# A change to a kernel

A Trainium2 kernel in raw Bass. Each change is traced through the code before it is run; then its result is given, and at the end why.

## The inputs

From the reference program:

~~~python
kernel_name = 'mk_conv_preact_d2_conv_nhwc256_r2_291665'
_drawn_inputs = setup_inputs
def setup_inputs(seed: int=0):
    np.random.seed(seed)
    _w = jnp.asarray
    def _rec_inputs():
        import jax
        import jax.numpy as jnp
        _gk = jax.random.key(seed)
        x = 7.22e-05 + 1 * jax.random.normal(jax.random.fold_in(_gk, 1), (32, 32, 32, 128), jnp.float32)
        return x
    x = _rec_inputs()
    def _L0_conv_setup():
        import jax, jax.numpy as jnp
        import numpy as np
        B, V, H, CIN, S = (32, 32, 32, 128, 128)
        key = jax.random.key(seed)
        k1, k2 = jax.random.split(key)
        x = jax.random.normal(k1, (B, V, H, CIN), dtype=jnp.float32)
        accumulators = jax.random.uniform(k2, (V, H, CIN, S), dtype=jnp.float32, minval=0.1, maxval=1.1)
        return {'x': x, 'accumulators': accumulators}
    _L0_conv_all = _L0_conv_setup()
    _L0_conv_in = {k: v for k, v in _L0_conv_all.items() if k in ('accumulators',)}
    del _L0_conv_all
    def _L1_conv_setup():
        import jax, jax.numpy as jnp
        import numpy as np
        NEG_SLOPE = 0.01
        LN_EPS = 1e-05
        L2_EPS = 1e-12
        key = jax.random.key(seed)
        ks = jax.random.split(key, 8)
        B, T, N, C = (16, 32, 32, 128)
        local_feat = jax.random.normal(ks[0], (B, T, N, C), dtype=jnp.float32)
        global_feat = jax.random.normal(ks[1], (B, C), dtype=jnp.float32)
        pos = jax.random.normal(ks[2], (B, T * N, 3), dtype=jnp.float32)
        adj_w = jax.random.normal(ks[3], (C, C), dtype=jnp.float32) * (1.0 / np.sqrt(C))
        affine_w = jax.random.normal(ks[4], (C, C), dtype=jnp.float32) * np.sqrt(2.0 / C)
        affine_b = jnp.zeros((C,), dtype=jnp.float32)
        ln_g = jnp.ones((C,), dtype=jnp.float32)
        ln_b = jnp.zeros((C,), dtype=jnp.float32)
        return {'local_feat': local_feat, 'global_feat': global_feat, 'pos': pos, 'adj_w': adj_w, 'affine_w': affine_w, 'affine_b': affine_b, 'ln_g': ln_g, 'ln_b': ln_b}
    _L1_conv_all = _L1_conv_setup()
    _L1_conv_in = {k: v for k, v in _L1_conv_all.items() if k in ('global_feat', 'pos', 'adj_w', 'affine_w', 'affine_b', 'ln_g', 'ln_b')}
    del _L1_conv_all
    return {'x': x, 'L0_conv_accumulators': _L0_conv_in['accumulators'], 'L1_conv_global_feat': _L1_conv_in['global_feat'], 'L1_conv_pos': _L1_conv_in['pos'], 'L1_conv_adj_w': _L1_conv_in['adj_w'], 'L1_conv_affine_w': _L1_conv_in['affine_w'], 'L1_conv_affine_b': _L1_conv_in['affine_b'], 'L1_conv_ln_g': _L1_conv_in['ln_g'], 'L1_conv_ln_b': _L1_conv_in['ln_b']}
def setup_inputs(seed=0):
    import zlib
    import numpy as np
    out = dict(_drawn_inputs(seed))
    spreads = {'L1_conv_affine_b': (0.0, 0.1), 'L1_conv_ln_g': (1.0, 0.2), 'L1_conv_ln_b': (0.0, 0.1)}
    factors = {}
    for name, (base, spread) in spreads.items():
        noise = np.random.default_rng([zlib.crc32(name.encode()), seed]).standard_normal(out[name].shape)
        drawn = base * np.exp(spread * noise) if base else spread * noise
        out[name] = jnp.asarray(drawn.astype(out[name].dtype))
    for name, factor in factors.items():
        out[name] = (out[name] * factor).astype(out[name].dtype)
    return out
~~~

## The kernel

This version passes the check below. Parts that the changes do not touch are left out, as marked.

~~~python
from contextlib import ExitStack
import concourse.bass as bass
import numpy as np
from concourse import mybir
F32 = mybir.dt.float32
F32R = mybir.dt.float32r
I32 = mybir.dt.int32
ALU = mybir.AluOpType
ACT = mybir.ActivationFunctionType
AX = mybir.AxisListType
P = 128
B = 32
NPOS = 1024
C = 128
G = 32
GC = C // G
Q = P // B
J = NPOS // Q
GN_EPS, LN_EPS, NORM_MIN, SLOPE, SHARP = 1e-5, 1e-5, 1e-12, 0.01, 5.0
CJ = 4
CW = CJ * C
NCH = J // CJ
WS = 4
ZS = 4
AHEAD = 3
U0 = 8
SP0 = 4
SP1 = NCH // U0
GPC = G // U0
TT = NPOS // P
HT = TT // 2
HW = HT * C
UN = 2 * TT
SB = 4
PB = 3
SLOT = [k % PB for k in range(UN - 1)] + [1]
SINCE = [next(d for d in range(1, UN) if SLOT[k - d] == SLOT[k]) for k in range(UN)]
LAG = 3
LIMIT = 64.0
def build(nc, x, acc, adj_w, aff_w, aff_b, ln_g, ln_b, stat_dram, out):
    ctx = ExitStack()
    with ctx:
        def sem(name):
            return ctx.enter_context(nc.semaphore(name))
        def sb(name, shape, dt=F32, c=ctx):
            return c.enter_context(nc.sbuf_tensor(name, shape, dt))
        X = sb("X", [P, J, C])
# ... lines 48 to 52 left out
        Whi = sb("Whi", [P, C], F32R)
        Wlo = sb("Wlo", [P, C], F32R)
        half_p = sb("half_p", [P, TT])
        half_n = sb("half_n", [P, G])
        MR = sb("MR", [P, 2, G])
        flag = sb("flag", [1, 1], I32)
        l0 = ExitStack()
        Wt = sb("Wt", [P, WS, Q, CJ, C], c=l0)
        Z = sb("Z", [P, ZS, CJ, C], c=l0)
        E = sb("E", [P, 2, CJ, C], c=l0)
        ET = sb("ET", [P, 2, CJ, C], c=l0)
        LP = sb("LP", [P, 2, CJ, C], c=l0)
        LS = sb("LS", [P, 2, CJ, C], c=l0)
        nmx = sb("nmx", [P, ZS, CJ], c=l0)
        st = sb("st", [P, SP1, G, 6], c=l0)
        dev = sb("dev", [P, G, SP1, 2], c=l0)
        gsum = sb("gsum", [P, G], c=l0)
        gvar = sb("gvar", [P, G], c=l0)
        col = sb("col", [P, 1], c=l0)
        mcol = sb("mcol", [P, 2], c=l0)
        ones = sb("ones", [P, B], c=l0)
        same_image = sb("same_image", [P, P], c=l0)
# ... lines 75 to 78 left out
        tok = sb("tok", [P, TT, C], c=l1)
# ... lines 80 to 82 left out
        uTh = sb("uTh", [P, 3, HW], F32R, l1)
# ... lines 84 to 89 left out
        hf = sb("hf", [P, HT, C], c=l1)
        OT = sb("OT", [P, HW], c=l1)
        Y = sb("Y", [P, 2, HT, C], c=l1)
        YQ = OT[:, :].rearrange("p (t c) -> p t c", c=C)
        mrb = sb("mrb", [P, 2, G], c=l1)
        n2 = sb("n2", [P, TT], c=l1)
        nrm = sb("nrm", [P, 2, TT], c=l1)
        junk = sb("junk", [P, 2, C], c=l1)
        rn = sb("rn", [P, TT], c=l1)
# ... lines 99 to 106 left out
        PS = ctx.enter_context(nc.psum_tensor("PS", [P, 8, 512], F32))
        TP = [PS[:, i, :] for i in (0, 1)]
        PP = [PS[:, i, :] for i in (2, 3)]
        SS = [PS[:, i, :] for i in (4, 5)]
        MISC = PS[:, 6, :]
        SL = [PS[:, i, :] for i in range(SB)]
        OO = [PS[:, i, :] for i in (4, 5)]
        WB = [PS[:, i, :] for i in (6, 7)]
# ... lines 115 to 118 left out
        s_ac = sem("s_ac")
# ... lines 120 to 125 left out
        s_st = sem("s_st")
        s_gs = sem("s_gs")
        s_gp = sem("s_gp")
        s_zc = sem("s_zc")
        s_z = sem("s_z")
        s_min = sem("s_min")
# ... lines 132 to 135 left out
        s_ln = sem("s_ln")
        s_lw = sem("s_lw")
        s_x1 = sem("s_x1")
        s_stout = sem("s_stout")
        s_mrb = sem("s_mrb")
        s_tok = sem("s_tok")
        s_free = sem("s_free")
        s_res = sem("s_res")
        s_out = [sem(f"s_out{i}") for i in (0, 1)]
        s_cent = sem("s_cent")
        s_gn = sem("s_gn")
# ... lines 147 to 149 left out
        s_rn = sem("s_rn")
        s_unit = sem("s_unit")
        s_T = sem("s_T")
# ... lines 153 to 157 left out
        s_uTl = sem("s_uTl")
# ... lines 159 to 185 left out
        g_tr = sem("g_tr")
        g_cp = sem("g_cp")
        g_av = sem("g_av")
        NST = 8
        NV = 5
        NCONST = 5 + 1 + 2 * Q - 1
        block = ctx.enter_context(nc.Block())
        out_v = out.rearrange("b (p t) c -> b p t c", t=TT)
        @block.sync
        def _(sp):
# ... lines 196 to 210 left out
            with sp.Fori(1, NCH // WS) as r:
                for slot in range(WS):
                    load_weights(r * WS + slot, slot, r * WS + slot - WS + 1, True)
            def gather(b):
                for q in range(Q):
                    r = q * B + b
                    sp.dma_start(tok[q * B:(q + 1) * B, :, :],
                                 X[r:r + 1, :, :].rearrange("o (p t) c -> o p (t c)", t=TT)).then_inc(s_tok, 16)
            def gather_stats(b):
                if b:
                    sp.wait_ge(s_gn, b)
                sp.dma_start(mrb[:, :, :], stat_dram[b:b + 1, :, :].broadcast_to([P, 2, G])).then_inc(s_mrb, 16)
            def gather_residual(b, e):
                if 2 * b + e:
                    sp.wait_ge(s_y4, 2 * b + e)
                for q in range(Q):
                    r = q * B + b
                    sp.dma_start(res[q * B:(q + 1) * B, :, :],
                                 X[r:r + 1, :, :].rearrange("o (p e t) c -> o p e (t c)", e=2, t=HT)[:, :, e, :])\
                        .then_inc(s_res, 16)
            def store(b, e):
                sp.wait_ge(s_y4, 2 * b + e + 1)
                sp.dma_start(out_v[b, :, e * HT:(e + 1) * HT, :], Y[:, e, :, :]).then_inc(s_out[e], 16)
            sp.wait_ge(s_x1, NCH)
            gather(0)
            gather_residual(0, 0)
            sp.wait_ge(s_gp, 2)
            sp.dma_start(stat_dram, MR[0:B, :, :]).then_inc(s_stout, 16)
            sp.wait_ge(s_stout, 16)
            gather_stats(0)
            sp.wait_ge(s_flag, 1)
            bounded = sp.value_load(flag[0:1, 0:1], min_val=0, max_val=1)
            with sp.If(bounded == 1):
                gather_stats(1)
                sp.wait_ge(s_T, 2)
                gather(1)
                for b in range(B):
                    if b + 2 < B:
                        gather_stats(b + 2)
# ... lines 250 to 257 left out
                gather_residual(B - 1, 1)
                store(B - 1, 1)
            with sp.Else():
                for b in range(B):
                    store(b, 0)
                    gather_residual(b, 1)
                    store(b, 1)
# ... lines 265 to 272 left out
        def _(pool):
# ... lines 274 to 281 left out
                n += 1
            assert n == NCONST
            def inverse_deviation(turn):
                pool.wait_ge(s_st, NST * (turn + 1))
                pool.tensor_tensor(MR[:, 1, :], gvar[:, :], half_n[:, :], ALU.pow).then_inc(s_gp, 1)
            def normalise(c, u, first):
                xc = X[:, bass.ds(c * CJ, CJ), :].rearrange("p j (g k) -> p j g k", k=GC)
                z = Z[:, u % ZS, :, :].rearrange("p j (g k) -> p j g k", k=GC)
                if not first:
                    pool.wait_ge(s_e, c - ZS + 1)
                pool.tensor_tensor(z, MR[:, 0, :].unsqueeze(1).unsqueeze(3).broadcast_to([P, CJ, G, GC]), xc,
                                   ALU.subtract).then_inc(s_zc, 1)
                pool.wait_ge(s_zc, c + 1)
                pool.tensor_tensor(z, z, MR[:, 1, :].unsqueeze(1).unsqueeze(3).broadcast_to([P, CJ, G, GC]),
                                   ALU.mult).then_inc(s_z, 1)
            inverse_deviation(0)
            pool.wait_ge(s_gp, 1)
            for c in range(ZS):
                normalise(c, c, True)
            with pool.Fori(1, NCH // ZS) as i:
                for u in range(ZS):
                    normalise(i * ZS + u, u, False)
            inverse_deviation(1)
            tok_g = tok[:, :, :].rearrange("p t (g k) -> p t g k", k=GC)
            def centre(b):
                t = tok_g
                pool.wait_ge(s_mrb, b * 16 + 16)
                pool.wait_ge(s_tok, b * (16 * Q) + 16 * Q)
                pool.tensor_tensor(t, t, mrb[:, 0, :].unsqueeze(1).unsqueeze(3).broadcast_to([P, TT, G, GC]),
                                   ALU.subtract).then_inc(s_cent, 1)
            def group_norm(b):
                t = tok_g
                pool.wait_ge(s_cent, b + 1)
                pool.tensor_tensor(t, t, mrb[:, 1, :].unsqueeze(1).unsqueeze(3).broadcast_to([P, TT, G, GC]),
                                   ALU.mult).then_inc(s_gn, 1)
            def root(b, s):
                pool.wait_ge(s_sqr, (b + 1) * TT)
                pool.tensor_tensor(nrm[:, s, :], n2[:, :], half_p[:, :], ALU.pow).then_inc(s_root, 1)
            def unit(b):
                pool.wait_ge(s_rn, b + 1)
                pool.tensor_tensor(tok[:, :, :], tok[:, :, :], rn[:, :].unsqueeze(2).broadcast_to([P, TT, C]),
                                   ALU.mult).then_inc(s_unit, 1)
            def squares(b, e):
                pool.wait_ge(s_last, b * 2 + (e + 1))
# ... lines 326 to 335 left out
                pool.wait_ge(s_res, (b * 2 + (e + 1)) * (16 * Q))
                pool.tensor_tensor(Y[:, e, :, :], Y[:, e, :, :], res[:, :, :], ALU.add).then_inc(s_y4, 1)
            def image(b, s, first=False, second=False, last=False, late=False):
                if not last:
                    unit(b + 1)
                if not (first or second):
                    add_residual(b - 2, 1)
                if not first:
                    squares(b - 1, 0)
                    inverse_sd(b - 1, 0)
                    add_beta(b - 1, 0)
                    add_residual(b - 1, 0)
                    squares(b - 1, 1)
                if not (last or late):
                    centre(b + 2)
                if not first:
                    inverse_sd(b - 1, 1)
                if not (last or late):
                    group_norm(b + 2)
                if not first:
                    add_beta(b - 1, 1)
                if not (last or late):
                    pool.wait_ge(s_h, b * 2 + 2)
                    root(b + 2, s)
            def attention():
                centre(0)
                group_norm(0)
                root(0, 0)
                unit(0)
                centre(1)
                group_norm(1)
                root(1, 1)
                image(0, 0, first=True)
                image(1, 1, second=True)
                with pool.Fori(1, B // 2 - 1) as i:
                    image(i * 2, 0)
                    image(i * 2 + 1, 1)
                image(B - 2, 0, late=True)
                image(B - 1, 1, last=True)
                add_residual(B - 2, 1)
                for e in (0, 1):
                    squares(B - 1, e)
                    inverse_sd(B - 1, e)
                    add_beta(B - 1, e)
                    add_residual(B - 1, e)
# ... lines 381 to 398 left out
        def _(act):
# ... lines 400 to 402 left out
            def exps(c, u):
                act.wait_ge(s_min, c + 1)
                for i in range(CJ):
                    last = act.activation(E[:, u % 2, i, :], Z[:, u % ZS, i, :], ACT.Exp,
                                          bias=nmx[:, u % ZS, i:i + 1], scale=-1.0)
                last.then_inc(s_e, 1)
            def logs(c, u, early=False):
                act.wait_ge(s_prod, c + 1)
                if early:
                    act.wait_ge(s_sq, 1)
                else:
                    act.wait_ge(s_x1, c - 1)
                act.activation(LP[:, u % 2, :, :], PP[u % 2].rearrange("p (i c) -> p i c", c=C), ACT.Ln)
                act.activation(LS[:, u % 2, :, :], SS[u % 2].rearrange("p (i c) -> p i c", c=C), ACT.Ln)\
                    .then_inc(s_ln, 1)
            def step(c, u, first=False, last=False):
# ... lines 419 to 433 left out
            for c in range(NCH - U0, NCH):
                step(c, c, last=c == NCH - 1)
            logs(NCH - 1, NCH - 1)
            def token_squares(b, tiles, first=False):
                act.wait_ge(s_gn, b + 1)
                if not first:
                    act.wait_ge(s_root, b)
                for t in tiles:
                    if t >= 2 or not first:
                        act.wait_ge(s_sqr, b * TT + (t - 1))
                    act.activation(junk[:, t % 2, :], tok[:, t, :], ACT.Square, accum_out=n2[:, t:t + 1])\
                        .then_inc(s_sqr, 1)
            def tokens_T(b, s, e, freed):
                act.wait_ge(s_T, b * 2 + (e + 1))
                if freed is not None:
                    act.wait_ge(*freed)
                act.activation(nT[:, e * HW:(e + 1) * HW], WB[e], ACT.Copy).then_inc(s_nT, 1)
                act.activation(nTh[:, s, e * HW:(e + 1) * HW], WB[e], ACT.Copy).then_inc(s_nTh, 1)
            def queries_T(b, s, e, freed=None):
                act.wait_ge(s_U, b * 2 + (e + 1))
                if freed is not None:
                    act.wait_ge(*freed)
                act.activation(uTh[:, e * (1 + s), :], WB[e], ACT.Copy).then_inc(s_uTh, 1)
# ... lines 457 to 473 left out
            def image(b, s, first=False, second=False, last=False, late=False):
                for k in range(UN):
                    unit_step(b, k, first)
                    if k == 3 and not last:
                        tokens_T(b + 1, 1 - s, 0, None if first else (s_log, b * UN))
                    if k == 4 and not first:
                        take_output(b - 1, 1, (s_av, b * UN))
                    if k == 6 and not first:
                        take_rows(b - 1, 1, first=second)
                    if k == 7 and not last:
                        queries_T(b + 1, 1 - s, 0, (s_log, b * UN + TT))
                    if k == 8 and not last:
                        tokens_T(b + 1, 1 - s, 1, None)
                    if k == 12:
                        take_output(b, 0, (s_av, b * UN + TT), first=first)
                    if k == 12 and not last:
                        queries_T(b + 1, 1 - s, 1)
                    if k == 15:
                        take_rows(b, 0, first=first)
                    if k in (13, 14) and not (last or late):
                        token_squares(b + 2, range(HT) if k == 13 else range(HT, TT))
            def prepare(b):
                for e in (0, 1):
                    tokens_T(b, 0, e, None)
                for e in (0, 1):
                    queries_T(b, 0, e)
            def attention():
                token_squares(0, range(TT), first=True)
                prepare(0)
                token_squares(1, range(TT))
                image(0, 0, first=True)
                image(1, 1, second=True)
                with act.Fori(1, B // 2 - 1) as i:
                    image(i * 2, 0)
                    image(i * 2 + 1, 1)
                image(B - 2, 0, late=True)
                image(B - 1, 1, last=True)
                take_output(B - 1, 1, (s_av, B * UN))
                take_rows(B - 1, 1)
# ... lines 513 to 540 left out
        def _(dve):
# ... lines 542 to 559 left out
            def piece_stats(m, pieces, groups):
                for g in groups:
                    last = dve.bn_stats(st[:, m, g, :] if isinstance(m, int) else st[:, bass.ds(m, 1), g, :],
                                        X[:, bass.ds(m * (J // pieces), J // pieces), g * GC:(g + 1) * GC])
                return last
            def statistics(turn, pieces):
                parts = st[:, 0:pieces, :, :].rearrange("p m g (e s) -> p g m e s", s=3)
                n = J // pieces * GC // 2
                d = dev[:, :, 0:pieces, :]
                at = NST * turn
                dve.wait_ge(s_bn, SP0 + SP1 * turn)
                dve.tensor_reduce(gsum[:, :], parts[:, :, :, :, 1], AX.XY, ALU.add).then_inc(s_st, 1)
                dve.wait_ge(s_gs, 2 * turn + 1)
                dve.tensor_scalar(MR[:, 0, :], MISC[:, 0:G], 1.0 / (2 * pieces * Q), None, ALU.mult).then_inc(s_st, 1)
                dve.wait_ge(s_st, at + 2)
                dve.tensor_tensor(d, parts[:, :, :, :, 1],
                                  MR[:, 0, :].unsqueeze(2).unsqueeze(3).broadcast_to([P, G, pieces, 2]),
                                  ALU.subtract).then_inc(s_st, 1)
                dve.wait_ge(s_st, at + 3)
                dve.tensor_tensor(d, d, d, ALU.mult).then_inc(s_st, 1)
                dve.wait_ge(s_st, at + 4)
                dve.tensor_reduce(gvar[:, :], d, AX.XY, ALU.add).then_inc(s_st, 1)
                dve.tensor_reduce(gsum[:, :], parts[:, :, :, :, 2], AX.XY, ALU.add).then_inc(s_st, 1)
                dve.wait_ge(s_st, at + 6)
                dve.scalar_tensor_tensor(out=gsum[:, :], in0=gvar[:, :], scalar=float(n), in1=gsum[:, :],
                                         op0=ALU.mult, op1=ALU.add).then_inc(s_st, 1)
                dve.wait_ge(s_gs, 2 * turn + 2)
                dve.tensor_scalar(gvar[:, :], MISC[:, G:2 * G], 1.0 / (NPOS * GC), GN_EPS, ALU.mult, ALU.add)\
                    .then_inc(s_st, 1)
            for m in range(SP0):
                dve.wait_ge(s_x[m], 16)
                piece_stats(m, SP0, range(G)).then_inc(s_bn, 1)
            statistics(0, SP0)
            def minima(c, u):
                dve.wait_ge(s_z, c + 1)
                dve.tensor_reduce(nmx[:, u % ZS, :], Z[:, u % ZS, :, :], AX.X, ALU.min).then_inc(s_min, 1)
            def result(c, u):
                dve.wait_ge(s_ln, c + 1)
                for i in range(CJ):
                    last = dve.scalar_tensor_tensor(out=LP[:, u % 2, i, :], in0=LP[:, u % 2, i, :],
                                                    scalar=nmx[:, u % ZS, i:i + 1], in1=LS[:, u % 2, i, :],
                                                    op0=ALU.subtract, op1=ALU.subtract)
                last.then_inc(s_lw, 1)
                dve.wait_ge(s_lw, c + 1)
                xc = X[:, bass.ds(c * CJ, CJ), :]
                dve.tensor_tensor(xc, LP[:, u % 2, :, :], xc, ALU.add).then_inc(s_x1, 1)
            for c in range(AHEAD):
                minima(c, c)
            def chunks(i, first=False, last=False):
                if not first:
                    dve.wait_ge(s_x1, i * U0)
                for u in range(U0):
                    if not (last and u + AHEAD >= U0):
                        minima(i * U0 + (u + AHEAD), u + AHEAD)
                    result(i * U0 + u, u)
                    if not first:
                        done = piece_stats(i - 1, SP1, range(u * GPC, (u + 1) * GPC))
                if not first:
                    done.then_inc(s_bn, 1)
            chunks(0, first=True)
            with dve.Fori(1, NCH // U0 - 1) as i:
                chunks(i)
            chunks(NCH // U0 - 1, last=True)
            dve.wait_ge(s_x1, NCH)
            piece_stats(SP1 - 1, SP1, range(G)).then_inc(s_bn, 1)
            statistics(1, SP1)
            def inverse_norms(b, s):
                dve.wait_ge(s_root, b + 1)
                dve.tensor_scalar(nrm[:, s, :], nrm[:, s, :], NORM_MIN, None, ALU.max).then_inc(s_nmax, 1)
                dve.wait_ge(s_nmax, b + 1)
                dve.reciprocal(rn[:, :], nrm[:, s, :]).then_inc(s_rn, 1)
            def tokens_lower(b, s, e):
                dve.wait_ge(s_nTh, b * 2 + (e + 1))
                dve.tensor_tensor(nTl[:, s, e * HW:(e + 1) * HW], WB[e],
                                  nTh[:, s, e * HW:(e + 1) * HW].bitcast(F32), ALU.subtract).then_inc(s_nTl, 1)
            def queries_lower(b, s, e):
                dve.wait_ge(s_uTh, b * 2 + (e + 1))
                dve.tensor_tensor(uTl[:, e * (1 + s), :], WB[e], uTh[:, e * (1 + s), :].bitcast(F32),
                                  ALU.subtract).then_inc(s_uTl, 1)
            def values(b, s, e, first=False):
                n = b * 2 + (e + 1)
                dve.wait_ge(s_H, n)
                if not first:
                    dve.wait_ge(s_hl, n - 1)
                for t in range(HT):
                    last = dve.scalar_tensor_tensor(out=hf[:, t, :], in0=WB[e][:, t * C:(t + 1) * C],
                                                    scalar=nrm[:, s, e * HT + t:e * HT + t + 1], in1=b1[:, :],
                                                    op0=ALU.mult, op1=ALU.add)
                last.then_inc(s_h, 1)
# ... lines 649 to 700 left out
            def image(b, s, first=False, last=False, late=False):
                for k in range(UN):
                    weights_lower(b, k)
                    if k == 0 and not first:
                        last_channel(b - 1, 0)
                    if k == 1 and not first:
                        values(b, s, 1)
# ... lines 708 to 737 left out
            def prepare(b, first):
                inverse_norms(b, 0)
                tokens_lower(b, 0, 0)
                tokens_lower(b, 0, 1)
                for e in (0, 1):
                    queries_lower(b, 0, e)
                    values(b, 0, e, first=first and e == 0)
                    values_parts(b, 0, e)
# ... lines 746 to 748 left out
                scale_rows(b, e)
                leaky(b, e)
            def attention():
                prepare(0, True)
                inverse_norms(1, 1)
                image(0, 0, first=True)
                image(1, 1)
                with dve.Fori(1, B // 2 - 1) as i:
                    image(i * 2, 0)
                    image(i * 2 + 1, 1)
                image(B - 2, 0, late=True)
                image(B - 1, 1, last=True)
                finish(B - 1, 0)
                finish(B - 1, 1)
# ... lines 763 to 784 left out
        def _(pe):
# ... lines 786 to 788 left out
            pe.wait_ge(s_sq, 1)
            pe.matmul(PP[1][0:B, 0:1], ones[:, :], col[:, :], start=True, stop=True).then_inc(s_norm, 1)
            def sum_quarters(turn):
                for h in (0, 1):
                    pe.wait_ge(s_st, NST * turn + (1, 7)[h])
                    pe.matmul(MISC[:, h * G:(h + 1) * G], same_image[:, :], gsum[:, :], start=True, stop=True)\
                        .then_inc(s_gs, 1)
            sum_quarters(0)
            def transposes(c, u, first=False):
# ... lines 798 to 817 left out
            def chunks(i, first=False, last=False):
                for u in range(U0):
                    if not (last and u == U0 - 1):
                        transposes(i * U0 + (u + 1), u + 1, first=first and u == 0)
                    products(i * U0 + u, u, i * (U0 // WS * 16) + (u // WS + 1) * 16, first=first and u < 2)
# ... lines 823 to 839 left out
            def queries(b, s, e):
                n = b * 2 + (e + 1)
                pe.wait_ge(s_nTl, n)
                pe.wait_ge(s_nT, n)
                h = slice(e * HW, (e + 1) * HW)
                three(WB[e], Whi[:, :], Wlo[:, :], nTh[:, s, h], nTl[:, s, h]).then_inc(s_U, 1)
            def values(b, e):
                n = b * 2 + (e + 1)
                pe.wait_ge(s_uTl, n)
                for t in range(HT):
                    k = e * HT + t
                    last = pe.matmul(WB[e][:, t * C:(t + 1) * C], nT[:, k * C:(k + 1) * C], Ac[:, :],
                                     start=True, stop=True)
                last.then_inc(s_H, 1)
# ... lines 854 to 859 left out
                last.then_inc(s_E, 1)
            def logits(b, s, k, first):
                e, m = divmod(k, TT)
                if not (first and k < SB):
                    pe.wait_ge(s_pl, b * UN + (k + 1 - SB))
                t, u = slice(m * C, (m + 1) * C), e * (1 + s)
                three(SL[k % SB], nTh[:, s, t], nTl[:, s, t], uTh[:, u, :], uTl[:, u, :]).then_inc(s_log, 1)
            def attend(b, s, k, first):
                e, m = divmod(k, TT)
                if m == 0 and not first:
                    pe.wait_ge(s_ot, b * 2 + (e - 1))
                if k == 0:
                    pe.wait_ge(s_hl, b * 2 + 1)
                if k == HT:
                    pe.wait_ge(s_hl, b * 2 + 2)
                pe.wait_ge(s_pl, b * UN + (k + 1))
                three(OO[e], hh[:, s, m, :], hl[:, s, m, :], Ph[:, SLOT[k], :], Pl[:, SLOT[k], :],
                      start=m == 0, stop=m == TT - 1).then_inc(s_av, 1)
            def image(b, s, first=False, last=False, late=False):
                for k in range(UN):
                    logits(b, s, k, first)
                    if k >= LAG:
                        attend(b, s, k - LAG, first)
                    elif not first:
                        attend(b - 1, 1 - s, UN + k - LAG, False)
                    if k == 0 and not first:
                        values(b, 1)
                    if k == 3 and not last:
                        transpose_tokens(b + 1, 0, (s_h, 1) if first else (s_y, b * 2 - 1))
                    if k == 6 and not first:
                        rows(b - 1, 1, (s_h, b * 2 + 2))
                    if k == 7 and not last:
                        queries(b + 1, 1 - s, 0)
                    if k == 8 and not last:
                        transpose_tokens(b + 1, 1, (s_h, 2) if first else (s_y, b * 2))
                    if k == 11 and not last:
                        values(b + 1, 0)
                    if k == 12 and not last:
                        queries(b + 1, 1 - s, 1)
                    if k == 15:
                        rows(b, 0, (s_y, b * 2 - 1) if last else (s_h, b * 2 + 3))
            def prepare(b, freed):
                for e in (0, 1):
                    transpose_tokens(b, e, freed)
                for e in (0, 1):
                    queries(b, 0, e)
                    values(b, e)
            def attention():
                prepare(0, None)
                image(0, 0, first=True)
                image(1, 1)
                with pe.Fori(1, B // 2 - 1) as i:
                    image(i * 2, 0)
                    image(i * 2 + 1, 1)
                image(B - 2, 0, late=True)
                image(B - 1, 1, last=True)
                for k in range(UN - LAG, UN):
                    attend(B - 1, 1, k, False)
                rows(B - 1, 1, (s_y, 2 * (B - 1)))
# ... lines 919 to 962 left out
def kernel(x, L0_conv_accumulators, L1_conv_global_feat, L1_conv_pos, L1_conv_adj_w, L1_conv_affine_w,
# ... lines 964 to 976 left out
    arrays = {k: np.ascontiguousarray(v) for k, v in arrays.items()}
    nc = bacc.Bacc("TRN2", target_bir_lowering=False, num_devices=1)
    ins = [nc.dram_tensor(k, v.shape, F32, kind="ExternalInput").ap() for k, v in arrays.items()]
    stat_dram = nc.dram_tensor("group_stats", (B, 2, G), F32, kind="Internal").ap()
    out = nc.dram_tensor("out", (B, NPOS, C), F32, kind="ExternalOutput").ap()
    build(nc, *ins, stat_dram, out)
    r = run_bass_kernel_spmd(nc, [arrays], core_ids=[0])
    return r.results[0]["out"].reshape(B, 32, 32, C)
~~~

## The check

Each version is built for the chip and then run in the instruction-level simulator with its race detector on. The run must end, and the outputs must be finite and agree with the reference within bounds. A version can fail by a data race, a semaphore race, a deadlock, NaN or inf, wrong values, a read of memory that it has not written, or a refusal by the build. The simulator fills memory that was never written with NaN and refuses most reads of bytes that still belong to an earlier tile. The race detector takes semaphore waits and drains, with what follows from them, as order. Queue order serves between TensorE's matmuls and transposes, except in the row-tile case below; on another engine it does not order a compute instruction's write after an earlier compute instruction's read, whatever the distance. It also counts as data races, when nothing orders them, two engines on one PSUM bank and 32-partition quadrant, reads included; two matmuls from different row tiles of one tiling mode into one bank and quadrant; and two Pool instructions in which different Q7 cores both read or both write the same 16 partitions, the cores being counted from each operand's start partition. A wait on an engine's compute instruction covers its earlier compute instructions. Most reads of SBUF or PSUM bytes last written under another tensor's name are refused, padding included.

## Change 1, to the kernel above

~~~diff
--- before.py
+++ after.py
@@ -14,19 +14,23 @@
 C = 128
 G = 32
 GC = C // G
+GQ = G // 4
 Q = P // B
 J = NPOS // Q
 GN_EPS, LN_EPS, NORM_MIN, SLOPE, SHARP = 1e-5, 1e-5, 1e-12, 0.01, 5.0
 CJ = 4
+HCJ = CJ // 2
 CW = CJ * C
 NCH = J // CJ
 WS = 4
 ZS = 4
-AHEAD = 3
+MS = 8
+AHEAD = 4
+BEHIND = 6
 U0 = 8
 SP0 = 4
 SP1 = NCH // U0
-GPC = G // U0
+USKIP = 2
 TT = NPOS // P
 HT = TT // 2
 HW = HT * C
@@ -37,7 +41,7 @@
 SINCE = [next(d for d in range(1, UN) if SLOT[k - d] == SLOT[k]) for k in range(UN)]
 LAG = 3
 LIMIT = 64.0
-def build(nc, x, acc, adj_w, aff_w, aff_b, ln_g, ln_b, stat_dram, out):
+def build(nc, x, acc, adj_w, aff_w, aff_b, ln_g, ln_b, out):
     ctx = ExitStack()
     with ctx:
         def sem(name):
@@ -53,7 +57,7 @@
         Whi = sb("Whi", [P, C], F32R)
         Wlo = sb("Wlo", [P, C], F32R)
         half_p = sb("half_p", [P, TT])
-        half_n = sb("half_n", [P, G])
+        half_n = sb("half_n", [P, GQ])
         MR = sb("MR", [P, 2, G])
         flag = sb("flag", [1, 1], I32)
         l0 = ExitStack()
@@ -63,11 +67,14 @@
         ET = sb("ET", [P, 2, CJ, C], c=l0)
         LP = sb("LP", [P, 2, CJ, C], c=l0)
         LS = sb("LS", [P, 2, CJ, C], c=l0)
-        nmx = sb("nmx", [P, ZS, CJ], c=l0)
+        nmx = sb("nmx", [P, MS, CJ], c=l0)
         st = sb("st", [P, SP1, G, 6], c=l0)
         dev = sb("dev", [P, G, SP1, 2], c=l0)
         gsum = sb("gsum", [P, G], c=l0)
         gvar = sb("gvar", [P, G], c=l0)
+        gown = sb("gown", [P, GQ], c=l0)
+        gpow = sb("gpow", [P, GQ], c=l0)
+        spread = sb("spread", [P, G], c=l0)
         col = sb("col", [P, 1], c=l0)
         mcol = sb("mcol", [P, 2], c=l0)
         ones = sb("ones", [P, B], c=l0)
@@ -90,6 +97,7 @@
         hf = sb("hf", [P, HT, C], c=l1)
         OT = sb("OT", [P, HW], c=l1)
         Y = sb("Y", [P, 2, HT, C], c=l1)
+        Y_tok = Y[:, :, :, :].rearrange("p e t c -> p (e t) c")
         YQ = OT[:, :].rearrange("p (t c) -> p t c", c=C)
         mrb = sb("mrb", [P, 2, G], c=l1)
         n2 = sb("n2", [P, TT], c=l1)
@@ -136,7 +144,7 @@
         s_ln = sem("s_ln")
         s_lw = sem("s_lw")
         s_x1 = sem("s_x1")
-        s_stout = sem("s_stout")
+        s_x1b = sem("s_x1b")
         s_mrb = sem("s_mrb")
         s_tok = sem("s_tok")
         s_free = sem("s_free")
@@ -186,7 +194,7 @@
         g_tr = sem("g_tr")
         g_cp = sem("g_cp")
         g_av = sem("g_av")
-        NST = 8
+        NST = 10
         NV = 5
         NCONST = 5 + 1 + 2 * Q - 1
         block = ctx.enter_context(nc.Block())
@@ -211,15 +219,15 @@
             with sp.Fori(1, NCH // WS) as r:
                 for slot in range(WS):
                     load_weights(r * WS + slot, slot, r * WS + slot - WS + 1, True)
-            def gather(b):
+            def gather(b, to=tok):
                 for q in range(Q):
                     r = q * B + b
-                    sp.dma_start(tok[q * B:(q + 1) * B, :, :],
+                    sp.dma_start(to[q * B:(q + 1) * B, :, :],
                                  X[r:r + 1, :, :].rearrange("o (p t) c -> o p (t c)", t=TT)).then_inc(s_tok, 16)
             def gather_stats(b):
                 if b:
                     sp.wait_ge(s_gn, b)
-                sp.dma_start(mrb[:, :, :], stat_dram[b:b + 1, :, :].broadcast_to([P, 2, G])).then_inc(s_mrb, 16)
+                sp.dma_start(mrb[:, :, :], MR[b:b + 1, :, :].unsqueeze(1).broadcast_to([1, P, 2, G])).then_inc(s_mrb, 16)
             def gather_residual(b, e):
                 if 2 * b + e:
                     sp.wait_ge(s_y4, 2 * b + e)
@@ -232,18 +240,16 @@
                 sp.wait_ge(s_y4, 2 * b + e + 1)
                 sp.dma_start(out_v[b, :, e * HT:(e + 1) * HT, :], Y[:, e, :, :]).then_inc(s_out[e], 16)
             sp.wait_ge(s_x1, NCH)
+            sp.wait_ge(s_x1b, NCH)
             gather(0)
-            gather_residual(0, 0)
-            sp.wait_ge(s_gp, 2)
-            sp.dma_start(stat_dram, MR[0:B, :, :]).then_inc(s_stout, 16)
-            sp.wait_ge(s_stout, 16)
+            sp.wait_ge(s_st, 2 * NST)
             gather_stats(0)
             sp.wait_ge(s_flag, 1)
             bounded = sp.value_load(flag[0:1, 0:1], min_val=0, max_val=1)
             with sp.If(bounded == 1):
+                gather(1, Y_tok)
                 gather_stats(1)
-                sp.wait_ge(s_T, 2)
-                gather(1)
+                gather_residual(0, 0)
                 for b in range(B):
                     if b + 2 < B:
                         gather_stats(b + 2)
@@ -258,6 +264,7 @@
                 gather_residual(B - 1, 1)
                 store(B - 1, 1)
             with sp.Else():
+                gather_residual(0, 0)
                 for b in range(B):
                     store(b, 0)
                     gather_residual(b, 1)
@@ -282,8 +289,8 @@
                 n += 1
             assert n == NCONST
             def inverse_deviation(turn):
-                pool.wait_ge(s_st, NST * (turn + 1))
-                pool.tensor_tensor(MR[:, 1, :], gvar[:, :], half_n[:, :], ALU.pow).then_inc(s_gp, 1)
+                pool.wait_ge(s_st, NST * turn + NST - 2)
+                pool.tensor_tensor(gpow[:, :], gown[:, :], half_n[:, :], ALU.pow).then_inc(s_gp, 1)
             def normalise(c, u, first):
                 xc = X[:, bass.ds(c * CJ, CJ), :].rearrange("p j (g k) -> p j g k", k=GC)
                 z = Z[:, u % ZS, :, :].rearrange("p j (g k) -> p j g k", k=GC)
@@ -294,32 +301,44 @@
                 pool.wait_ge(s_zc, c + 1)
                 pool.tensor_tensor(z, z, MR[:, 1, :].unsqueeze(1).unsqueeze(3).broadcast_to([P, CJ, G, GC]),
                                    ALU.mult).then_inc(s_z, 1)
+            def add_output(c, u):
+                xc = X[:, bass.ds(c * CJ + HCJ, HCJ), :]
+                pool.wait_ge(s_lw, c + 1)
+                pool.tensor_tensor(xc, LP[:, u % 2, HCJ:CJ, :], xc, ALU.add).then_inc(s_x1b, 1)
             inverse_deviation(0)
-            pool.wait_ge(s_gp, 1)
-            for c in range(ZS):
-                normalise(c, c, True)
-            with pool.Fori(1, NCH // ZS) as i:
+            pool.wait_ge(s_st, NST)
+            for c in range(2 * ZS):
+                normalise(c, c, c < ZS)
+                if c >= BEHIND:
+                    add_output(c - BEHIND, c - BEHIND)
+            with pool.Fori(2, NCH // ZS) as i:
                 for u in range(ZS):
                     normalise(i * ZS + u, u, False)
+                    add_output(i * ZS + (u - BEHIND), u - BEHIND)
+            for c in range(NCH - BEHIND, NCH):
+                add_output(c, c)
             inverse_deviation(1)
-            tok_g = tok[:, :, :].rearrange("p t (g k) -> p t g k", k=GC)
-            def centre(b):
-                t = tok_g
+            def by_group(t):
+                return t.rearrange("p t (g k) -> p t g k", k=GC)
+            def centre(b, t=tok[:, :, :]):
+                t = by_group(t)
                 pool.wait_ge(s_mrb, b * 16 + 16)
                 pool.wait_ge(s_tok, b * (16 * Q) + 16 * Q)
                 pool.tensor_tensor(t, t, mrb[:, 0, :].unsqueeze(1).unsqueeze(3).broadcast_to([P, TT, G, GC]),
                                    ALU.subtract).then_inc(s_cent, 1)
-            def group_norm(b):
-                t = tok_g
+            def group_norm(b, t=tok[:, :, :]):
+                t = by_group(t)
                 pool.wait_ge(s_cent, b + 1)
                 pool.tensor_tensor(t, t, mrb[:, 1, :].unsqueeze(1).unsqueeze(3).broadcast_to([P, TT, G, GC]),
                                    ALU.mult).then_inc(s_gn, 1)
             def root(b, s):
                 pool.wait_ge(s_sqr, (b + 1) * TT)
                 pool.tensor_tensor(nrm[:, s, :], n2[:, :], half_p[:, :], ALU.pow).then_inc(s_root, 1)
-            def unit(b):
+            def unit(b, t=tok[:, :, :], freed=None):
                 pool.wait_ge(s_rn, b + 1)
-                pool.tensor_tensor(tok[:, :, :], tok[:, :, :], rn[:, :].unsqueeze(2).broadcast_to([P, TT, C]),
+                if freed is not None:
+                    pool.wait_ge(*freed)
+                pool.tensor_tensor(tok[:, :, :], t, rn[:, :].unsqueeze(2).broadcast_to([P, TT, C]),
                                    ALU.mult).then_inc(s_unit, 1)
             def squares(b, e):
                 pool.wait_ge(s_last, b * 2 + (e + 1))
@@ -336,7 +355,9 @@
                 pool.wait_ge(s_res, (b * 2 + (e + 1)) * (16 * Q))
                 pool.tensor_tensor(Y[:, e, :, :], Y[:, e, :, :], res[:, :, :], ALU.add).then_inc(s_y4, 1)
             def image(b, s, first=False, second=False, last=False, late=False):
-                if not last:
+                if first:
+                    unit(1, Y_tok, (s_T, 2))
+                elif not last:
                     unit(b + 1)
                 if not (first or second):
                     add_residual(b - 2, 1)
@@ -358,12 +379,9 @@
                     pool.wait_ge(s_h, b * 2 + 2)
                     root(b + 2, s)
             def attention():
-                centre(0)
-                group_norm(0)
+                centre(1, Y_tok)
                 root(0, 0)
-                unit(0)
-                centre(1)
-                group_norm(1)
+                group_norm(1, Y_tok)
                 root(1, 1)
                 image(0, 0, first=True)
                 image(1, 1, second=True)
@@ -404,7 +422,7 @@
                 act.wait_ge(s_min, c + 1)
                 for i in range(CJ):
                     last = act.activation(E[:, u % 2, i, :], Z[:, u % ZS, i, :], ACT.Exp,
-                                          bias=nmx[:, u % ZS, i:i + 1], scale=-1.0)
+                                          bias=nmx[:, u % MS, i:i + 1], scale=-1.0)
                 last.then_inc(s_e, 1)
             def logs(c, u, early=False):
                 act.wait_ge(s_prod, c + 1)
@@ -412,6 +430,7 @@
                     act.wait_ge(s_sq, 1)
                 else:
                     act.wait_ge(s_x1, c - 1)
+                    act.wait_ge(s_x1b, c - 1)
                 act.activation(LP[:, u % 2, :, :], PP[u % 2].rearrange("p (i c) -> p i c", c=C), ACT.Ln)
                 act.activation(LS[:, u % 2, :, :], SS[u % 2].rearrange("p (i c) -> p i c", c=C), ACT.Ln)\
                     .then_inc(s_ln, 1)
@@ -434,14 +453,14 @@
             for c in range(NCH - U0, NCH):
                 step(c, c, last=c == NCH - 1)
             logs(NCH - 1, NCH - 1)
-            def token_squares(b, tiles, first=False):
+            def token_squares(b, tiles, first=False, t_=tok):
                 act.wait_ge(s_gn, b + 1)
                 if not first:
                     act.wait_ge(s_root, b)
                 for t in tiles:
                     if t >= 2 or not first:
                         act.wait_ge(s_sqr, b * TT + (t - 1))
-                    act.activation(junk[:, t % 2, :], tok[:, t, :], ACT.Square, accum_out=n2[:, t:t + 1])\
+                    act.activation(junk[:, t % 2, :], t_[:, t, :], ACT.Square, accum_out=n2[:, t:t + 1])\
                         .then_inc(s_sqr, 1)
             def tokens_T(b, s, e, freed):
                 act.wait_ge(s_T, b * 2 + (e + 1))
@@ -474,6 +493,9 @@
             def image(b, s, first=False, second=False, last=False, late=False):
                 for k in range(UN):
                     unit_step(b, k, first)
+                    if k == 0 and first:
+                        queries_T(0, 0, 1)
+                        token_squares(1, range(HT, TT), t_=Y_tok)
                     if k == 3 and not last:
                         tokens_T(b + 1, 1 - s, 0, None if first else (s_log, b * UN))
                     if k == 4 and not first:
@@ -499,8 +521,10 @@
                     queries_T(b, 0, e)
             def attention():
                 token_squares(0, range(TT), first=True)
-                prepare(0)
-                token_squares(1, range(TT))
+                for e in (0, 1):
+                    tokens_T(0, 0, e, None)
+                queries_T(0, 0, 0)
+                token_squares(1, range(HT), t_=Y_tok)
                 image(0, 0, first=True)
                 image(1, 1, second=True)
                 with act.Fori(1, B // 2 - 1) as i:
@@ -569,7 +593,7 @@
                 at = NST * turn
                 dve.wait_ge(s_bn, SP0 + SP1 * turn)
                 dve.tensor_reduce(gsum[:, :], parts[:, :, :, :, 1], AX.XY, ALU.add).then_inc(s_st, 1)
-                dve.wait_ge(s_gs, 2 * turn + 1)
+                dve.wait_ge(s_gs, 3 * turn + 1)
                 dve.tensor_scalar(MR[:, 0, :], MISC[:, 0:G], 1.0 / (2 * pieces * Q), None, ALU.mult).then_inc(s_st, 1)
                 dve.wait_ge(s_st, at + 2)
                 dve.tensor_tensor(d, parts[:, :, :, :, 1],
@@ -583,37 +607,51 @@
                 dve.wait_ge(s_st, at + 6)
                 dve.scalar_tensor_tensor(out=gsum[:, :], in0=gvar[:, :], scalar=float(n), in1=gsum[:, :],
                                          op0=ALU.mult, op1=ALU.add).then_inc(s_st, 1)
-                dve.wait_ge(s_gs, 2 * turn + 2)
-                dve.tensor_scalar(gvar[:, :], MISC[:, G:2 * G], 1.0 / (NPOS * GC), GN_EPS, ALU.mult, ALU.add)\
-                    .then_inc(s_st, 1)
+                dve.wait_ge(s_gs, 3 * turn + 2)
+                for q in range(Q):
+                    rows, own = slice(q * B, (q + 1) * B), slice(G + q * GQ, G + (q + 1) * GQ)
+                    last = dve.tensor_scalar(gown[rows, :], MISC[rows, own], 1.0 / (NPOS * GC), GN_EPS,
+                                             ALU.mult, ALU.add)
+                last.then_inc(s_st, 1)
+                dve.wait_ge(s_gp, turn + 1)
+                for q in range(Q):
+                    rows, own = slice(q * B, (q + 1) * B), slice(q * GQ, (q + 1) * GQ)
+                    last = dve.tensor_copy(spread[rows, own], gpow[rows, :])
+                last.then_inc(s_st, 1)
+                dve.wait_ge(s_gs, 3 * turn + 3)
+                dve.tensor_copy(MR[:, 1, :], MISC[:, 2 * G:3 * G]).then_inc(s_st, 1)
+            dve.memset(spread[:, :], 0.0).then_inc(s_ac, 1)
+            dve.wait_ge(s_ac, 8)
             for m in range(SP0):
                 dve.wait_ge(s_x[m], 16)
                 piece_stats(m, SP0, range(G)).then_inc(s_bn, 1)
             statistics(0, SP0)
             def minima(c, u):
                 dve.wait_ge(s_z, c + 1)
-                dve.tensor_reduce(nmx[:, u % ZS, :], Z[:, u % ZS, :, :], AX.X, ALU.min).then_inc(s_min, 1)
+                dve.tensor_reduce(nmx[:, u % MS, :], Z[:, u % ZS, :, :], AX.X, ALU.min).then_inc(s_min, 1)
             def result(c, u):
                 dve.wait_ge(s_ln, c + 1)
                 for i in range(CJ):
                     last = dve.scalar_tensor_tensor(out=LP[:, u % 2, i, :], in0=LP[:, u % 2, i, :],
-                                                    scalar=nmx[:, u % ZS, i:i + 1], in1=LS[:, u % 2, i, :],
+                                                    scalar=nmx[:, u % MS, i:i + 1], in1=LS[:, u % 2, i, :],
                                                     op0=ALU.subtract, op1=ALU.subtract)
                 last.then_inc(s_lw, 1)
                 dve.wait_ge(s_lw, c + 1)
-                xc = X[:, bass.ds(c * CJ, CJ), :]
-                dve.tensor_tensor(xc, LP[:, u % 2, :, :], xc, ALU.add).then_inc(s_x1, 1)
+                xc = X[:, bass.ds(c * CJ, HCJ), :]
+                dve.tensor_tensor(xc, LP[:, u % 2, 0:HCJ, :], xc, ALU.add).then_inc(s_x1, 1)
             for c in range(AHEAD):
                 minima(c, c)
             def chunks(i, first=False, last=False):
-                if not first:
-                    dve.wait_ge(s_x1, i * U0)
                 for u in range(U0):
                     if not (last and u + AHEAD >= U0):
                         minima(i * U0 + (u + AHEAD), u + AHEAD)
                     result(i * U0 + u, u)
-                    if not first:
-                        done = piece_stats(i - 1, SP1, range(u * GPC, (u + 1) * GPC))
+                    if not first and u >= USKIP:
+                        if u == USKIP:
+                            dve.wait_ge(s_x1, i * U0)
+                            dve.wait_ge(s_x1b, i * U0)
+                        share = [(v * G) // (U0 - USKIP) for v in (u - USKIP, u - USKIP + 1)]
+                        done = piece_stats(i - 1, SP1, range(*share))
                 if not first:
                     done.then_inc(s_bn, 1)
             chunks(0, first=True)
@@ -621,6 +659,7 @@
                 chunks(i)
             chunks(NCH // U0 - 1, last=True)
             dve.wait_ge(s_x1, NCH)
+            dve.wait_ge(s_x1b, NCH)
             piece_stats(SP1 - 1, SP1, range(G)).then_inc(s_bn, 1)
             statistics(1, SP1)
             def inverse_norms(b, s):
@@ -628,6 +667,19 @@
                 dve.tensor_scalar(nrm[:, s, :], nrm[:, s, :], NORM_MIN, None, ALU.max).then_inc(s_nmax, 1)
                 dve.wait_ge(s_nmax, b + 1)
                 dve.reciprocal(rn[:, :], nrm[:, s, :]).then_inc(s_rn, 1)
+            def first_group_norm():
+                t = tok[:, :, :].rearrange("p t (g k) -> p t g k", k=GC)
+                dve.wait_ge(s_mrb, 16)
+                dve.wait_ge(s_tok, 16 * Q)
+                dve.tensor_tensor(t, t, mrb[:, 0, :].unsqueeze(1).unsqueeze(3).broadcast_to([P, TT, G, GC]),
+                                  ALU.subtract).then_inc(s_cent, 1)
+                dve.wait_ge(s_cent, 1)
+                dve.tensor_tensor(t, t, mrb[:, 1, :].unsqueeze(1).unsqueeze(3).broadcast_to([P, TT, G, GC]),
+                                  ALU.mult).then_inc(s_gn, 1)
+            def first_unit():
+                dve.wait_ge(s_rn, 1)
+                dve.tensor_tensor(tok[:, :, :], tok[:, :, :], rn[:, :].unsqueeze(2).broadcast_to([P, TT, C]),
+                                  ALU.mult).then_inc(s_unit, 1)
             def tokens_lower(b, s, e):
                 dve.wait_ge(s_nTh, b * 2 + (e + 1))
                 dve.tensor_tensor(nTl[:, s, e * HW:(e + 1) * HW], WB[e],
@@ -701,6 +753,13 @@
             def image(b, s, first=False, last=False, late=False):
                 for k in range(UN):
                     weights_lower(b, k)
+                    if k == 0 and first:
+                        queries_lower(0, 0, 1)
+                    if k in (1, 2) and first:
+                        values(0, 0, k - 1, first=k == 1)
+                        values_parts(0, 0, k - 1)
+                    if k == 2 and first:
+                        inverse_norms(1, 1)
                     if k == 0 and not first:
                         last_channel(b - 1, 0)
                     if k == 1 and not first:
@@ -749,8 +808,12 @@
                 scale_rows(b, e)
                 leaky(b, e)
             def attention():
-                prepare(0, True)
-                inverse_norms(1, 1)
+                first_group_norm()
+                inverse_norms(0, 0)
+                first_unit()
+                for e in (0, 1):
+                    tokens_lower(0, 0, e)
+                queries_lower(0, 0, 0)
                 image(0, 0, first=True)
                 image(1, 1)
                 with dve.Fori(1, B // 2 - 1) as i:
@@ -789,9 +852,9 @@
             pe.wait_ge(s_sq, 1)
             pe.matmul(PP[1][0:B, 0:1], ones[:, :], col[:, :], start=True, stop=True).then_inc(s_norm, 1)
             def sum_quarters(turn):
-                for h in (0, 1):
-                    pe.wait_ge(s_st, NST * turn + (1, 7)[h])
-                    pe.matmul(MISC[:, h * G:(h + 1) * G], same_image[:, :], gsum[:, :], start=True, stop=True)\
+                for h, (step, t) in enumerate(((1, gsum), (7, gsum), (9, spread))):
+                    pe.wait_ge(s_st, NST * turn + step)
+                    pe.matmul(MISC[:, h * G:(h + 1) * G], same_image[:, :], t[:, :], start=True, stop=True)\
                         .then_inc(s_gs, 1)
             sum_quarters(0)
             def transposes(c, u, first=False):
@@ -860,6 +923,8 @@
                 last.then_inc(s_E, 1)
             def logits(b, s, k, first):
                 e, m = divmod(k, TT)
+                if first and k == 0:
+                    pe.wait_ge(s_uTl, 1)
                 if not (first and k < SB):
                     pe.wait_ge(s_pl, b * UN + (k + 1 - SB))
                 t, u = slice(m * C, (m + 1) * C), e * (1 + s)
@@ -882,6 +947,10 @@
                         attend(b, s, k - LAG, first)
                     elif not first:
                         attend(b - 1, 1 - s, UN + k - LAG, False)
+                    if k == 0 and first:
+                        queries(0, 0, 1)
+                    if k in (1, 2) and first:
+                        values(0, k - 1)
                     if k == 0 and not first:
                         values(b, 1)
                     if k == 3 and not last:
@@ -905,7 +974,9 @@
                     queries(b, 0, e)
                     values(b, e)
             def attention():
-                prepare(0, None)
+                for e in (0, 1):
+                    transpose_tokens(0, e, None)
+                queries(0, 0, 0)
                 image(0, 0, first=True)
                 image(1, 1)
                 with pe.Fori(1, B // 2 - 1) as i:
@@ -977,8 +1048,7 @@
     arrays = {k: np.ascontiguousarray(v) for k, v in arrays.items()}
     nc = bacc.Bacc("TRN2", target_bir_lowering=False, num_devices=1)
     ins = [nc.dram_tensor(k, v.shape, F32, kind="ExternalInput").ap() for k, v in arrays.items()]
-    stat_dram = nc.dram_tensor("group_stats", (B, 2, G), F32, kind="Internal").ap()
     out = nc.dram_tensor("out", (B, NPOS, C), F32, kind="ExternalOutput").ap()
-    build(nc, *ins, stat_dram, out)
+    build(nc, *ins, out)
     r = run_bass_kernel_spmd(nc, [arrays], core_ids=[0])
     return r.results[0]["out"].reshape(B, 32, 32, C)
~~~

### Trace

1. The hunks in order.
- Constants: GQ=8, HCJ=2, MS=8, AHEAD=4, BEHIND=6, USKIP=2; GPC goes.
- build loses stat_dram. half_n becomes [P,8]; nmx becomes 8 slots; gown, gpow and spread are new; Y_tok is a view of Y.
- s_x1b replaces s_stout; NST goes from 8 to 10.
- SP: gather takes a target, gather_stats reads MR in SBUF, gather(1) goes to Y_tok without its s_T wait, and gather_residual(0,0) moves.
- Pool: compact pow; add_output on half of X; centre(0), group_norm(0) and unit(0) leave.
- ACT: nmx modulo 8, an s_x1b wait, split token_squares and queries_T.
- DVE: gown, spread and MR steps, half of the X add, piece_stats from u=2, first_group_norm, first_unit, and part of prepare inside image.
- PE: a third sum into MISC columns 64..95, with prepare split the same way.
- kernel: the DRAM tensor goes.

2. Statistics. Turn 0: gsum reaches s_st 1, MR mean 2, d 3 and 4, gvar 5, gsum 6 and 7, gown 8, spread 9, MR deviation 10. Pool waits `NST * turn + NST - 2` = 8, then 18. PE waits 1, 7, 9, then 11, 17, 19, and s_gs reaches 3, then 6. DVE waits 1, 2, 3, then 4, 5, 6. All counts meet. MISC writes and reads alternate through these waits, so the bank has one engine at a time.

3. Who fills spread? The memset writes all 32 columns and the four copies write columns 8q..8q+7 of partitions 32q..32q+31. same_image sums the quarters, which gives every quarter all 32 groups. All starts are at multiples of 32 partitions. `dve.wait_ge(s_ac, 8)` depends on seven other increments of s_ac, whose lines are left out.

4. Chunk loop, nmx. At u=4 of the first trip, minima(8) writes slot 0, last used by chunk 0. result(0) is earlier on DVE and `dve.wait_ge(s_lw, c + 1)` covers it. exps(0) reading slot 0 precedes the product and s_ln 1, which result(0) waited on. Slot 0 is free. For Z, normalise(4) waits s_e 1, and exps(0) followed minima(0).

5. Can the Pool interleaving lock? add_output(0) follows normalise(6) and needs s_lw 1. DVE reaches result(0) after minima(4), which needs s_z 5, already given. logs(2) needs s_x1b 1, the same add_output(0). normalise(6) needs s_e 3, so exps(2), which products(2) needs anyway. In a middle trip i=1 at u=2, DVE waits s_x1b 8, hence add_output(7) after normalise(13). That needs s_e 10; minima up to 14 stand before the wait. The exact ACT order in step() is left out; the printed lines close no cycle. The last Pool adds are chunks 58..63, so s_x1b ends at 64.

6. X halves: DVE writes j 0..1 of a chunk, Pool j 2..3. piece_stats(i-1) reads 32 j, eight chunks, behind both waits. The shares 0,5,10,16,21,26,32 cover all groups. LP is reused by logs(c) after both s_x1 and s_x1b reach c-1. These close.

7. Gather of statistics. `MR[b:b+1, :, :].unsqueeze(1).broadcast_to([1, P, 2, G])` keeps one partition in dim 0 and repeats by a zero step inside the row; the destination is plain. SP waits s_st 20, the write of MR[:,1,:], so MR is complete.

8. s_gn and s_cent now have two incrementing engines. DVE gives s_cent 1 and s_gn 1. Pool centre(1) waits s_mrb 32, whose second 16 come from gather_stats(1) after `sp.wait_ge(s_gn, b)` with b=1. Pool's increments therefore follow DVE's. That pair is ordered.

9. s_tok. gather(0) issues four DMAs, each +16, after s_x1 and s_x1b reach 64. SP then waits s_st 20, issues gather_stats(0), waits s_flag 1, and in the If runs `gather(1, Y_tok)`, four more DMAs on the same s_tok. The removed block held `sp.wait_ge(s_T, 2)` before gather(1); s_T 2 followed from transposes of tok, hence from the completed gather(0). Does anything still prove that gather(0) has landed before gather(1) is issued?

10. s_st 20 comes from the DVE chain of step 2, which reads st, MISC and gpow and never waits on s_tok. s_mrb is not waited on by SP. The lines that set the flag are left out, but DVE's first_group_norm, the first printed consumer of s_tok, sits in attention(), as Pool's centre does, the path SP's flag selects. No printed order leads from gather(0) to the flag. gather_stats(1), with its s_gn 1 wait, stands after gather(1), too late.

11. Consumer: `dve.wait_ge(s_tok, 16 * Q)` is a wait for 64. With gather(1) in flight, s_tok can reach 64 from increments of both gathers. The Trainium skill's DMA page states that completion is not FIFO per issuing engine and that two DMAs in flight on one semaphore can pass the lower wait early. Unless another wait covers gather(0), the wait can thus be met by different increments, and DVE may subtract on tok rows still being written. Within gather(0) alone the full 64 was needed from all four, so that sharing was sound. Pool's centre(1) waits 128, the full total, which is sound.

12. Is the issue gap a defence? The statistics chain takes time, but time is not an order: the race detector takes waits and drains, with what follows from them. SP's queue order alone does not show that gather(0) has landed. The suspicion stands.

13. Attention start. PE queries(0,0,1) writes bank 7 after s_nTl 2; values(0,0) writes bank 6 after s_uTl 1, when queries_lower has finished reading. logits(0) waits s_uTl 1 and uses bank 0. attend starts at k=3 with s_hl 1 given by DVE at k=1. unit(1, Y_tok) waits s_T 2, so tok is not overwritten before the transposes read it. root(1) needs s_sqr 32, and ACT gives the last eight at k=0. No further fault appears here; unit_step and values_parts are left out.

14. Weighing. The only hard suspicion is s_tok: that increments of gather(1) can satisfy the 64-wait meant for gather(0), with no intervening order. The same hole would leave tok's writes unordered with DVE's read, but its origin would be the semaphore, met at that wait. The hidden s_ac count and flag lines are the remaining uncertainty. The forecast is a semaphore race at `dve.wait_ge(s_tok, 16 * Q)`.

Verdict before the run: it fails with a semaphore race (chance of passing: 12 in 100).

### Result

The version passed the check.

## Why change 1 passed

A near version read memory that it had not written, or went out of bounds:

~~~text
RuntimeError: Attempt to read data for sbuf tensor uTh (id: 42) accessed memory that's potentially conflicting with
  - Wt (line 50, 
~~~

From that version to this one:

~~~diff
--- before.py
+++ after.py
@@ -924,4 +924,6 @@
             def logits(b, s, k, first):
                 e, m = divmod(k, TT)
+                if first and k == 0:
+                    pe.wait_ge(s_uTl, 1)
                 if not (first and k < SB):
                     pe.wait_ge(s_pl, b * UN + (k + 1 - SB))
~~~

The place most easily broken is PE's first logits. The old `prepare(0, None)` ran `values(b, e)`, whose `pe.wait_ge(s_uTl, n)` ordered PE after ACT's `uTh` copy and DVE's `uTl` subtraction. The new `attention()` keeps only the two `transpose_tokens` calls and `queries(0, 0, 0)` before `image(0, 0, first=True)`, and both values calls move behind logits 0.

The added `if first and k == 0:` with `pe.wait_ge(s_uTl, 1)` restores that order: DVE's `queries_lower` waits on `s_uTh`, so `s_uTl` 1 covers both operands. The near version lacks only this wait. Its message names a read of `uTh` whose bytes still belong to `Wt`. Since the wait stands only at logits 0, and DVE's `queries_lower` has its own wait on `s_uTh`, this is logits 0, ahead of ACT's `queries_T(0, 0, 0)`. The deciding rule is the check's: most reads of bytes last written under another tensor's name are refused. The second half is first read at k=8, after `values(0, 1)` at k=2 has waited for `s_uTl` 2.

`s_tok` was not reported either. No printed line orders `gather(0)`'s completion before `gather(1, Y_tok)`. Unprinted code, such as that behind `s_flag`, may order `gather(1, Y_tok)`'s increments after those of `gather(0)` or after the wait for 64; the result does not show it. The Trainium skill's DMA page denies FIFO completion per issuing engine, and a pass alone is no proof for a chip.

The trace in hindsight. Step 14 went wrong as a forecast. From `dve.wait_ge(s_tok, 16 * Q)` and `gather(1, Y_tok)` it derived a reported semaphore race. Step 14 turned step 10's true finding, that no printed order leads through `s_flag`, into "no intervening order". The run reported nothing there. Step 10's finding supported at most a doubt, not a near-certain failure.

Step 13 did name the right line, "logits(0) waits s_uTl 1", but did not say that it replaces the wait inside the removed `prepare`, nor follow `uTl` 2 to k=8. Its count for root(1) is also false: `(b + 1) * TT` with `TT` = 8 is `s_sqr` 16, not 32, and ACT gives the last four at k=0, from `range(HT, TT)`, not eight. The order it concludes still holds.

Step 5 is incomplete: before DVE's wait for `s_x1b` 8 stands minima(14), which needs normalise(14) and so `s_e` 11, not only normalise(13) with `s_e` 10. That normalise stands behind add_output(7), which needs `s_lw` 8, already given, so the order closes.

To carry over. When a prologue is split and part of it moves behind the first consumer, list the waits inside the moved calls and check that the consumer still waits for each operand it reads. An order that may pass through unprinted lines supports a risk, not a firm forecast of failure.
